# A change to a kernel

A Trainium2 kernel in raw Bass. Each change is traced through the code before it is run; then its result is given, and at the end why.

## The inputs

From the reference program:

~~~python
kernel_name = 'mk_conv_attn_hybrid_d2_conv_nhwc128_r4_942bb1'
~~~

The reference program's inputs, by name, type and shape:

~~~text
x: float32 [16, 56, 56, 32]
L0_conv_norm1_g: float32 [32]
L0_conv_norm1_b: float32 [32]
L0_conv_qkv_w: float32 [96, 32]
L0_conv_qkv_b: float32 [96]
L0_conv_out_w: float32 [32, 32]
L0_conv_out_b: float32 [32]
L0_conv_pe_table: float32 [4, 169]
L0_conv_norm2_g: float32 [32]
L0_conv_norm2_b: float32 [32]
L0_conv_mlp_w1: float32 [128, 32]
L0_conv_mlp_b1: float32 [128]
L0_conv_mlp_w2: float32 [32, 128]
L0_conv_mlp_b2: float32 [32]
L1_attn_Wq: float32 [32, 32]
L1_attn_bq: float32 [32]
L1_attn_Wk: float32 [32, 32]
L1_attn_bk: float32 [32]
L1_attn_Wv: float32 [32, 32]
L1_attn_bv: float32 [32]
L1_ffn_gate_w: float32 [16, 32]
L1_ffn_gate_b: float32 [16]
L1_ffn_weight1: float32 [16, 33, 128]
L1_ffn_weight2: float32 [16, 129, 32]
~~~

## The kernel

This version passes the check below. Parts that the changes do not touch are left out, as marked.

~~~python
from contextlib import ExitStack
import numpy as np
import concourse.bass as bass
from concourse import mybir
F32 = mybir.dt.float32
F16 = mybir.dt.float16
ALU = mybir.AluOpType
ACT = mybir.ActivationFunctionType
AX_X = mybir.AxisListType.X
B, H, W, C = 16, 56, 56, 32
S = H * W
WS, SHIFT, NH = 7, 3, 4
HD = C // NH
HIDDEN = 4 * C
L = WS * WS
GB = 4
G = B // GB
NC = H // WS
CT = WS * W
NU = W // WS // 2
HALO = H + SHIFT
SP = W // 2
PI = S // SP
T = 128
NT = -(-S // T)
TL = S - (NT - 1) * T
KN = 448
NK = S // KN
QC = 4 * T
NQ = -(-S // QC)
E, TOP, EH = 16, 8, 128
DEPTH = 4
LAG = 2
PB = 8
NEG = -3.0e38
VS_REP, VS_FOLD, VS_BV = 1, 5, 6
VS_GN = VS_BV + 2 + 2 * G
VS_STAGE0 = VS_GN + 2
CONST = {}
# ... lines 40 to 44 left out
NCONST = _at
# ... lines 46 to 48 left out
    def put(name, value):
        at, w = CONST[name]
        c[:, at:at + w] = value
# ... lines 52 to 72 left out
def conv_attention_moe(nc, a, cst_d, out):
    ctx = ExitStack()
    with ctx:
        ctx.enter_context(nc.allow_non_contiguous_dma("small weights, token rows"))
        def sb(name, shape, dt=F32):
            return ctx.enter_context(nc.sbuf_tensor(name, shape, dt))
        def sem(name):
            return ctx.enter_context(nc.semaphore(name))
        xa_d = nc.dram_tensor("xa_scratch", (B * C, S), F32, kind="Internal").ap()
        res_d = nc.dram_tensor("res_scratch", (B * C, S), F32, kind="Internal").ap()
# ... lines 83 to 111 left out
        ARENA = 21600
        arena = sb("arena", [128, ARENA])
        at = [0]
        def carve(n, parts=128):
            v = arena[0:parts, at[0]:at[0] + n]
            at[0] += n
            assert at[0] <= ARENA
            return v
# ... lines 120 to 139 left out
        xa = carve(CT)
        rt = carve(CT)
        at[0] = 0
        xr = carve(S, 96)
        q2 = [carve(S // 2).bitcast(F16) for _ in range(2)]
        k2 = [carve(S // 2).bitcast(F16) for _ in range(2)]
        hi = carve(KN).bitcast(F16).rearrange("p (i n) -> p i n", i=2)
        pk = carve(DEPTH * 2 * QC).rearrange("p (i n) -> p i n", i=DEPTH)
        vf = [carve(NT * C).rearrange("p (t n) -> p t n", t=NT) for _ in range(2)]
        ua = carve(QC)
        res = [carve(NT * C).rearrange("p (t c) -> p t c", t=NT) for _ in range(2)]
        mxp = carve(4 * 8).rearrange("p (t n) -> p t n", t=4)
        mq = carve(8)
        rden = carve(8)
        oa = carve(2 * 4 * C).rearrange("p (i t c) -> p i t c", i=2, t=4)
        lnc = carve(NT * C).rearrange("p (t c) -> p t c", t=NT)
        lnq = carve(NT * C).rearrange("p (t c) -> p t c", t=NT)
        lnv = carve(5 * NT).rearrange("p (i t) -> p i t", i=5)
# ... lines 158 to 173 left out
        ps = ctx.enter_context(nc.psum_tensor("ps", [128, 8, 512], F32))
        def cv(name, parts=128, at_=0):
            o, w = CONST[name]
            return cst[at_:at_ + parts, o:o + w]
# ... lines 178 to 197 left out
        att = {n: sem("attn_" + n) for n in (
            "load", "prod", "hi", "vprod", "vcopy", "score1", "mxp", "maxall", "mrow", "mcopy", "score2", "exp",
            "av", "acopy", "out", "rden", "o", "tok", "ln", "ss", "xf", "ring")}
# ... lines 201 to 204 left out
        VB_, PT_, XB, YB, ZB = 2, 3, 5, 6, 7
        x_d = a["x"].rearrange("b h w c -> b (h w) c")
        out_d = out.rearrange("b h w c -> b (h w) c")
        def col(v):
            return v.rearrange("(n o) -> n o", o=1)
        def image(g, row, rows):
            return ximg[:, bass.ds(g * HALO + row, rows), :]
        def tile_rows(t):
            return T if t < NT - 1 else TL
        def chunk_tiles(c):
            return range(4 * c, min(4 * c + 4, NT))
        def chunk_cols(c):
            return min(QC, S - QC * c)
        steps2 = []
        for c in range(NQ - 1):
            for t in range(0, NT - 1, 2):
                steps2.append((c, [(t, 0), (t + 1, QC)], [(T, 0, 2, QC)]))
            steps2.append((c, [(NT - 1, 0)], [(TL, 0, 1, QC)]))
        per = QC // TL
        steps2.append((NQ - 1, [(t, TL * t) for t in range(2 * per)], [(T, 0, 2, QC)]))
        steps2.append((NQ - 1, [(t, TL * (t - 2 * per)) for t in range(2 * per, NT)], [(T, 0, 1, QC), (TL, 1, 1, TL)]))
        NSTEP = len(steps2)
        assert NT == 3 * per + 1 and NSTEP % DEPTH == 0
        first_of = [[x[0] for x in steps2].index(c) for c in range(NQ)]
        last_of = [first_of[c + 1] - 1 for c in range(NQ - 1)] + [NSTEP - 1]
        def sums_at(x):
            y = x - LAG
            k = (y + (NSTEP if y < 0 else 0)) - first_of[steps2[y][0]]
            if k == NT // 2:
                return [y]
            return [y - 1, y] if k % 2 else []
        summed_at = [x + LAG for x in last_of]
        out_at = [x + LAG + 1 for x in last_of]
        over_at = [x + LAG + 2 for x in last_of]
        def chunks_at(when, x):
            return [(c, 0) for c in range(NQ) if when[c] == x] + [(c, 1) for c in range(NQ) if when[c] == x + NSTEP]
        NV = -(-NT // 7)
        FP = NK * NT
        lead = [("proj", n) for n in range(2 * NK)] + [("value", n) for n in range(NV)] + \
               [("max", k) for k in range(NK * 4)]
        jobs = [("max", k) for k in range(NK * 4, FP)] + lead
        NJ = len(jobs)
        def jobs_until(x):
            return min(NJ, NJ * (x + 1) // (NSTEP - 3))
        def jobs_at(x, last):
            part = range(jobs_until(x - 1) if x else 0, jobs_until(x))
            return [(j, *jobs[j]) for j in part if not (last and j >= FP - 28)]
        turn_at = {}
        for c in range(1, NQ):
            need = min(NK * 4 * (c + 1), FP) - 28
            turn_at[min(x for x in range(NSTEP) if jobs_until(x) >= need) + 1] = c
        turn_at[min(x for x in range(NSTEP) if jobs_until(x) >= NJ) + 1] = NQ
        assert all(x <= (first_of + [NSTEP])[c] - 1 for x, c in turn_at.items()) and len(turn_at) == NQ
        LN_AT = 8
        NX = -(-NT // 4)
        weights = 5 + 2 + 9 * GB + 1 + 12 + 2 + PB
        @block.sync
        def _(sp):
            sp.dma_start(cst[:, :], cst_d).then_inc(s_cst, 16)
            count = [0]
            def load(dst, src):
                sp.dma_start(dst, src).then_inc(s_w, 16)
                count[0] += 1
            def load_input(g):
                if g:
                    sp.wait_ge(s_xorder, g)
                sp.dma_start(xin.rearrange("p b n c -> p b (n c)"), x_d[GB * g:GB * (g + 1)].rearrange("b (p n) c -> p b (n c)", p=PI))\
                  .then_inc(s_xin, 16)
# ... lines 273 to 313 left out
            def load_image(b):
                if isinstance(b, int):
                    xa_i, res_i = xa_b[b], res_b[b]
                else:
                    xa_i, res_i = (v[bass.ds(b, 1)].rearrange("o p n -> (o p) n") for v in (xa_b, res_b))
                sp.dma_start(xr[0:C, :], xa_i).then_inc(att["load"], 16)
                sp.dma_start(xr[2 * C:3 * C, :], res_i).then_inc(att["load"], 16)
# ... lines 321 to 337 left out
        def _(pool):
# ... lines 339 to 347 left out
            def subtract(v, u):
                i = u % 2
                pool.wait_ge(conv["max"], v + 1)
                s3 = sc[0:113, i, :].rearrange("p (m k) -> p m k", k=L)
                pool.tensor_tensor(s3, s3, mx[0:113, i, :].rearrange("p (m o) -> p m o", o=1)
                                   .broadcast_to([113, GB * NH, L]), ALU.subtract).then_inc(conv["sub"], 1)
            def probabilities(v, u):
                i = u % 2
                pool.wait_ge(conv["rsum"], v + 1)
                pool.tensor_tensor(pr[0:113, i, :].rearrange("p (m k) -> p m k", k=64)[:, :, 0:L],
                                   ex[0:113, i, :].rearrange("p (m k) -> p m k", k=L),
                                   mx[0:113, 2 + i, :].rearrange("p (m o) -> p m o", o=1)
                                   .broadcast_to([113, GB * NH, L]), ALU.mult).then_inc(conv["prob"], 1)
            def residual(n):
                pool.wait_ge(ln[2]["norm"], n + 1)
                if not (isinstance(n, int) and n == 0):
                    pool.wait_ge(conv["stored"], n * 32)
                pool.tensor_tensor(rt[:, :], t1[:, :], xa[:, :], ALU.add).then_inc(conv["rt"], 1)
            def chunk(it, post=True, pre=True):
                for u in range(NU):
                    v = it * NU + u
                    if u + 1 < NU or pre:
                        probabilities(v + 1, u + 1)
                    if u == 0 and post:
                        residual(it - 2)
                    if u + 2 < NU or pre:
                        subtract(v + 2, u + 2)
# ... lines 375 to 386 left out
            def slot(b):
                return 0 if isinstance(b, int) and b == B - 1 else b + 1
            def tokens(b, p, c):
                k, rows = len(chunk_tiles(c)), tile_rows(4 * c)
                i = (NQ * p + c) % 2
                pool.wait_ge(att["o"], b * NQ + c + 1)
                pool.tensor_tensor(tok[0:rows, bass.ds(slot(b), 1), 4 * c:4 * c + k, :].rearrange("p o t c -> p (o t) c"),
                                   oa[0:rows, i, 0:k, :], res[p][0:rows, 4 * c:4 * c + k, :], ALU.add)\
                    .then_inc(att["tok"], 1)
            def normalize_slot(b):
                k = 0 if isinstance(b, int) and b == B else b
                pool.wait_ge(att["ln"], b * 5 + 5)
                pool.tensor_tensor(lnv[:, 4, :], lnv[:, 3, :], half[:, :], ALU.pow).then_inc(s_pow, 1)
                pool.wait_ge(s_pow, b + 1)
                pool.tensor_tensor(xf[:, :, bass.ds(k, 1), :].rearrange("p t o c -> p (t o) c"), lnc[:, :, :],
                                   lnv[:, 4, :].rearrange("p (t o) -> p t o", o=1).broadcast_to([128, NT, C]),
                                   ALU.mult).then_inc(att["xf"], 1)
            def image_steps(b, p, first=False):
                for x in range(NSTEP):
                    for c, late in chunks_at(out_at, x):
                        if not (late and first):
                            tokens(b - late, (p + late) % 2, c)
                    if x == LN_AT + 12:
                        normalize_slot(b)
# ... lines 411 to 421 left out
        def _(act):
# ... lines 423 to 431 left out
            for g in range(G):
                act.wait_ge(s_xin, 16 * (g + 1))
                if g >= 2:
                    act.wait_ge(s_xt, NK * (g - 1))
                act.activation(xin2[:, g % 2], xin.rearrange("p b n c -> p n b c"), ACT.Copy).then_inc(s_xorder, 1)
            act.wait_ge(s_vec, VS_GN)
            act.activation(gn[:, :, 2], gn[:, :, 1], ACT.Sqrt, bias=cv("eps")[:, 0:1]).then_inc(s_gsd, 1)
            def square(n, k, bank, bias=None):
                act.wait_ge(ln[k]["center"], n + 1)
                if bias is None:
                    act.activation(sq[:, :], ps[:, bank, 0:CT], ACT.Square).then_inc(ln[k]["square"], 1)
                else:
                    act.activation(sq[:, :], ps[:, bank, 0:CT], ACT.Square, bias=bias).then_inc(ln[k]["square"], 1)
            def root(n, k):
                act.wait_ge(ln[k]["var"], n + 1)
                act.activation(sd[:, k, :], ps[:, ZB, 0:CT], ACT.Sqrt, bias=cv("eps")[:, 0:1]).then_inc(ln[k]["std"], 1)
            def exponentials(v, u):
                act.wait_ge(conv["sub"], v + 1)
                act.activation(ex[0:113, u % 2, :], sc[0:113, u % 2, :], ACT.Exp).then_inc(conv["exp"], 1)
            def probs_a(v, u):
                act.wait_ge(conv["ptrans"], 2 * v + 1)
                act.activation(pt[:, u % 2, 0:4 * 113].rearrange("p (n q) -> p n q", q=113),
                               ps[:, PT_, :].rearrange("p (n q) -> p n q", q=128)[:, :, 0:113], ACT.Copy)\
                   .then_inc(conv["pcopy_a"], 1)
            def weighted_copy(v, u):
                act.wait_ge(conv["av"], v + 1)
                at_ = 4 * C * 2 + 2 * L * (u % 2)
                act.activation(oc[:, :].rearrange("p (r w c) -> p w r c", r=WS, c=WS)[:, 2 * u:2 * u + 2],
                               ps[:, VB_, at_:at_ + 2 * L].rearrange("p (w r c) -> p w r c", r=WS, c=WS), ACT.Copy)\
                   .then_inc(conv["oc"], 1)
            def queries(n):
                act.wait_ge(conv["qz"], n * 2 + 1)
                for j in range(GB):
                    act.activation(qz[:, j, :], ps[:, YB, 0:CT], ACT.Identity, bias=bv[:, BQM + j:BQM + j + 1],
                                   scale=bv[:, SQM + j:SQM + j + 1])
            def keys(n):
                act.wait_ge(conv["qz"], n * 2 + 2)
                for h in range(NH):
                    last = act.activation(kz[:, h, :], ps[:, ZB, 0:CT], ACT.Identity, bias=bv[:, BKH + h:BKH + h + 1],
                                          scale=cv("head4")[:, h:h + 1])
                last.then_inc(conv["kz"], 1)
            def gelu(n, j):
                act.wait_ge(conv["hid"], n * GB + j + 1)
                act.activation(gh[:, j, :], ps[:, (XB, XB, XB, YB)[j], 0:CT], ACT.Gelu, bias=bv[:, B1:B1 + 1])\
                   .then_inc(conv["gelu"], 1)
# ... lines 477 to 527 left out
            root(G * NC - 1, 1)
            for j in range(GB):
                gelu(G * NC - 1, j)
            square(G * NC - 1, 2, YB)
            root(G * NC - 1, 2)
            def split_or_copy(b, kind, n, j):
                bank = 4 + j % 2
                if kind == "proj":
                    act.wait_ge(att["prod"], b * (2 * NK) + n + 1)
                    act.activation(hi[0:96, n % 2, :], ps[0:96, bank, 0:KN], ACT.Copy).then_inc(att["hi"], 1)
                elif kind == "value":
                    p = par(b)
                    act.wait_ge(att["vprod"], b * NV + n + 1)
                    k = min(7, NT - 7 * n)
                    if n == NV - 1:
                        k -= 1
                        act.activation(vf[p][0:TL, NT - 1, :], ps[0:TL, bank, 2 * C * k:2 * C * k + C], ACT.Copy)
                    src = ps[:, bank, 0:2 * C * k].rearrange("p (t n) -> p t n", n=2 * C)
                    act.activation(vf[p][:, 7 * n:7 * n + k, :], src[:, :, 0:C], ACT.Copy).then_inc(att["vcopy"], 1)
            def max_row(b, p, c):
                n = chunk_cols(c)
                act.wait_ge(att["mrow"], b * NQ + c + 1)
                act.activation(q2[p][96:97, QC * c:QC * c + n], ps[96:97, 7, 0:n], ACT.Copy).then_inc(att["mcopy"], 1)
            def sums_copy(b, c):
                n = chunk_cols(c)
                act.wait_ge(att["av"], b * NSTEP + last_of[c] + 1)
                act.activation(ua[:, 0:n], ps[:, 6, 0:n], ACT.Copy).then_inc(att["acopy"], 1)
            def image_steps(b, p, first=False, last=False):
                par_of[0] = p
                for x in range(NSTEP):
                    act.wait_ge(att["score2"], b * NSTEP + x + 1)
                    if x >= DEPTH or not first:
                        act.wait_ge(att["av"], b * NSTEP + x - DEPTH + 1)
                    for rows, bank, k, n in steps2[x][2]:
                        e = act.activation(
                            pk[0:rows, x % DEPTH, QC * bank:QC * (bank + k)].rearrange("p (k n) -> p k n", k=k)[:, :, 0:n],
                            ps[0:rows, 2 * (x % 2) + bank:2 * (x % 2) + bank + k, 0:n], ACT.Exp, scale=float(C) ** -0.5)
                    e.then_inc(att["exp"], 1)
                    for j, kind, n in jobs_at(x, last):
                        if kind != "max":
                            split_or_copy(b + 1, kind, n, j + NJ * p)
                    if x in turn_at and not (last and turn_at[x] == NQ):
                        if turn_at[x] == NQ:
                            max_row(b + 1, 1 - p, 0)
                        else:
                            max_row(b, p, turn_at[x])
                    for c, late in chunks_at(summed_at, x):
                        if not (late and first):
                            sums_copy(b - late, c)
            par_of = [1]
            def par(b):
                return 1 - par_of[0]
# ... lines 580 to 591 left out
            for h in range(B // PB):
                for gg in range(2):
# ... lines 594 to 597 left out
                    for n in range(NK):
                        act.wait_ge(moe["logit"], NK * (2 * h + gg) + n + 1)
                        act.activation(lg[64 * gg:64 * gg + 64, KN * n:KN * n + KN], ps[64 * gg:64 * gg + 64, 7, 0:KN],
                                       ACT.Identity, bias=gateb[64 * gg:64 * gg + 64, 0:1]).then_inc(moe["logitc"], 1)
                act.wait_ge(moe["top"], 2 * h + 2)
                act.activation(pe_[:, :], lg[:, :], ACT.Exp, bias=st[:, 0:1], accum_out=st[:, 1:2]).then_inc(moe["exp"], 1)
                for n in range(1, NX, 2):
                    act.wait_ge(moe["mt"], NX * h + n + 1)
# ... lines 606 to 611 left out
        def _(dve):
            steps = [0]
            def step(ins, wait=True):
                steps[0] += 1
                ins.then_inc(s_vec, 1)
                if wait:
                    dve.wait_ge(s_vec, steps[0])
            def bcast(v, n):
                return v.rearrange("p (o c) -> p o c", o=1).broadcast_to([v.shape[0], n, v.shape[1]])
# ... lines 621 to 633 left out
            def mask(name, n):
                return cv(name).rearrange("p (j o) -> p j o", o=1).broadcast_to([128, GB, n])
# ... lines 636 to 687 left out
            def place(n):
                return n // NC, n % NC
            def group_norm(n):
                g, c = place(n)
                mean = gn[:, bass.ds(g, 1), 0]
                rstd = gn[:, bass.ds(g, 1), 3]
                xg3 = xg[:, :].rearrange("p (r c) -> p r c", c=W)
                src = image(g, c * WS, WS)
                dve.tensor_scalar(xg3[:, :, SHIFT:W], src[:, :, 0:W - SHIFT], mean, rstd, ALU.subtract, ALU.mult)
                dve.tensor_scalar(xg3[:, :, 0:SHIFT], src[:, :, W - SHIFT:W], mean, rstd, ALU.subtract, ALU.mult)\
                   .then_inc(conv["xg"], 1)
            def bias_and_max(v, u):
                i = u % 2
                dve.wait_ge(conv["score"], v + 1)
                dve.tensor_tensor(sc[0:113, i, :].rearrange("p (b j n) -> p b j n", b=2, j=2),
                                  ps[0:113, 0:2, 0:2 * NH * L].rearrange("p b (j n) -> p b j n", j=2),
                                  relb[0:113, :, :].rearrange("p (b j h) k -> p b j (h k)", b=1, j=1)
                                  .broadcast_to([113, 2, 2, NH * L]), ALU.add).then_inc(conv["bias"], 1)
                dve.wait_ge(conv["bias"], v + 1)
                dve.tensor_reduce(mx[0:113, i, :], sc[0:113, i, :].rearrange("p (m k) -> p m k", k=L), AX_X, ALU.max)\
                   .then_inc(conv["max"], 1)
            def sums(v, u):
                i = u % 2
                dve.wait_ge(conv["exp"], v + 1)
                dve.tensor_reduce(mx[0:113, 2 + i, :], ex[0:113, i, :].rearrange("p (m k) -> p m k", k=L), AX_X, ALU.add)\
                   .then_inc(conv["sum"], 1)
                dve.wait_ge(conv["sum"], v + 1)
                dve.reciprocal(mx[0:113, 2 + i, :], mx[0:113, 2 + i, :]).then_inc(conv["rsum"], 1)
            def probs_b(v, u):
                dve.wait_ge(conv["ptrans"], 2 * v + 2)
                dve.tensor_copy(pt[:, u % 2, 4 * 113:8 * 113].rearrange("p (n q) -> p n q", q=113),
                                ps[:, PT_ + 1, :].rearrange("p (n q) -> p n q", q=128)[:, :, 0:113])\
                   .then_inc(conv["pcopy_b"], 1)
            def values_copy(v, u):
                dve.wait_ge(conv["vprod"], v + 1)
                dve.tensor_tensor(vs[0:113, u % 2, :].rearrange("p (m a c) -> p m a c", a=2, c=C),
                                  ps[0:113, VB_, 0:2 * GB * C].rearrange("p (m a c) -> p m a c", a=1, c=C)
                                  .broadcast_to([113, 2 * GB, 2, C]),
                                  cv("vhead", 113).rearrange("p (m a c) -> p m a c", m=1, a=2)
                                  .broadcast_to([113, 2 * GB, 2, C]), ALU.mult).then_inc(conv["vcopy"], 1)
            def normalize(n, k, bank, dst):
                dve.wait_ge(ln[k]["std"], n + 1)
                dve.reciprocal(rs[:, k, :], sd[:, k, :]).then_inc(ln[k]["rstd"], 1)
# ... lines 731 to 733 left out
                    def rows(v):
                        return v.rearrange("p (r w c) -> p r w c", r=WS, c=WS)
# ... lines 736 to 742 left out
            def attention_norm(n):
                if not (isinstance(n, int) and n == 0):
                    dve.wait_ge(conv["stored"], n * 32)
                normalize(n, 2, YB, xa[:, :])
            def skip_connection(n):
                g, c = place(n)
                if not (isinstance(n, int) and n == 0):
                    dve.wait_ge(conv["rt"], n)
                dve.wait_ge(conv["y"], n + 1)
                dve.scalar_tensor_tensor(t1[:, :], ps[:, ZB, 0:CT], pv[:, M2B:M2B + 1],
                                         image(g, c * WS + SHIFT, WS).rearrange("p r c -> p (r c)"), ALU.add, ALU.add)\
                   .then_inc(conv["t1"], 1)
# ... lines 755 to 805 left out
            dve.memset(xr[32:33, :], 1.0)
            for p in range(2):
                dve.memset(vf[p][:, NT - 1, :], 0.0)
                last = dve.memset(k2[p][96:97, :], 1.0)
            last.then_inc(s_clear2, 1)
            def consume(b, p, kind, n, j, done):
                bank = 4 + j % 2
                if kind == "proj":
                    dst, m = (q2[p], "lo_q") if n < NK else (k2[p], "lo_k")
                    cols = slice(KN * (n % NK), KN * (n % NK) + KN)
                    dve.wait_ge(att["hi"], b * (2 * NK) + n + 1)
                    dve.scalar_tensor_tensor(dst[0:96, cols], hi[0:96, n % 2, :], cv(m, 96), ps[0:96, bank, 0:KN],
                                             ALU.mult, ALU.add).then_inc(att["ring"], 1)
                elif kind == "value":
                    dve.wait_ge(att["vcopy"], b * NV + n + 1)
                    k = min(7, NT - 7 * n)
                    if n == NV - 1:
                        k -= 1
                        dve.tensor_copy(res[p][0:TL, NT - 1, :], ps[0:TL, bank, 2 * C * k + C:2 * C * (k + 1)])
                    dve.tensor_copy(res[p][:, 7 * n:7 * n + k, :],
                                    ps[:, bank, 0:2 * C * k].rearrange("p (t n) -> p t n", n=2 * C)[:, :, C:2 * C])\
                       .then_inc(att["ring"], 1)
                else:
                    t, m = n // NK, n % NK
                    c = t // 4
                    rows, i = tile_rows(t), t % 4
                    dve.wait_ge(att["score1"], b * FP + n + 1)
                    dve.tensor_reduce(mxp[0:rows, i, m:m + 1], ps[0:rows, bank, 0:KN], AX_X, ALU.max)\
                       .then_inc(att["ring"], 1)
                    if m == NK - 1:
                        dve.wait_ge(att["ring"], done)
                        at_ = 4 * ((NQ * p + c) % 2) + i
                        dve.tensor_reduce(mq[0:rows, at_:at_ + 1], mxp[0:rows, i, 0:NK], AX_X, ALU.max)\
                           .then_inc(att["maxall"], 1)
            def weighted(b, p, c):
                k, rows = len(chunk_tiles(c)), tile_rows(4 * c)
                i = (NQ * p + c) % 2
                o4 = ps[0:rows, 6, 0:(C + 1) * k].rearrange("p (t n) -> p t n", n=C + 1)
                dve.wait_ge(att["out"], b * NQ + c + 1)
                if not (isinstance(b, int) and b == 0 and c < 2):
                    dve.wait_ge(att["tok"], b * NQ + c - 1)
                dve.reciprocal(rden[0:rows, 0:k], o4[:, :, C]).then_inc(att["rden"], 1)
                dve.wait_ge(att["rden"], b * NQ + c + 1)
                rd = rden[0:rows, 0:k].rearrange("p (t o) -> p t o", o=1).broadcast_to([rows, k, C])
                dve.tensor_tensor(oa[0:rows, i, 0:k, :], o4[:, :, 0:C], rd, ALU.mult).then_inc(att["o"], 1)
            def center_slot(b, part):
                k = 0 if isinstance(b, int) and b == B else b
                tb = tok[:, bass.ds(k, 1), :, :].rearrange("p o t c -> p (o t) c")
                if part == 0:
                    if not (isinstance(b, int) and b == 0):
                        dve.wait_ge(att["tok"], b * NQ)
                        dve.wait_ge(att["xf"], b)
                    dve.tensor_reduce(lnv[:, 0, :], tb, AX_X, ALU.add).then_inc(att["ln"], 1)
                elif part == 1:
                    dve.wait_ge(att["ln"], b * 5 + 1)
                    dve.tensor_scalar(lnv[:, 1, :], lnv[:, 0, :], 1.0 / C, None, ALU.mult).then_inc(att["ln"], 1)
                elif part == 2:
                    dve.wait_ge(att["ln"], b * 5 + 2)
                    dve.tensor_tensor(lnc[:, :, :], tb, lnv[:, 1, :].rearrange("p (t o) -> p t o", o=1)
                                      .broadcast_to([128, NT, C]), ALU.subtract).then_inc(att["ln"], 1)
                elif part == 3:
                    dve.wait_ge(att["ln"], b * 5 + 3)
                    dve.tensor_tensor(lnq[:, :, :], lnc[:, :, :], lnc[:, :, :], ALU.mult).then_inc(att["ln"], 1)
                elif part == 4:
                    dve.wait_ge(att["ln"], b * 5 + 4)
                    dve.tensor_reduce(lnv[:, 2, :], lnq[:, :, :], AX_X, ALU.add).then_inc(att["ss"], 1)
                else:
                    dve.wait_ge(att["ss"], b + 1)
                    dve.tensor_scalar(lnv[:, 3, :], lnv[:, 2, :], 1.0 / C, 1e-5, ALU.mult, ALU.add)\
                       .then_inc(att["ln"], 1)
            def image_steps(b, p, first=False, last=False):
                for x in range(NSTEP):
                    for c, late in chunks_at(over_at, x):
                        if not (late and first):
                            weighted(b - late, (p + late) % 2, c)
                    for j, kind, n in jobs_at(x, last):
                        ahead = j >= FP - 28
                        consume(b + 1 if ahead else b, 1 - p if ahead else p, kind, n, j + NJ * p,
                                b * NJ + len(lead) + j + 1)
                    if LN_AT <= x < LN_AT + 12 and (x - LN_AT) % 2 == 0:
                        center_slot(b, (x - LN_AT) // 2)
            for j, (kind, n) in enumerate(lead):
                consume(0, 0, kind, n, j, j + 1)
            image_steps(0, 0, first=True)
            with dve.Fori(0, B // 2 - 1) as i:
# ... lines 891 to 902 left out
            def mwait(ins):
                mstep[0] += 1
                ins.then_inc(moe["mk"], 1)
                dve.wait_ge(moe["mk"], mstep[0])
            for h in range(B // PB):
                for gg in range(2):
                    for n in range(0, NX, 2):
                        dve.wait_ge(moe["xft"], NX * (2 * h + gg) + n + 1)
                        dve.tensor_copy(xft[:, QC * n:QC * n + chunk_cols(n)], ps[:, n, 0:chunk_cols(n)])\
                           .then_inc(moe["xftc_v"], 1)
                dve.wait_ge(moe["logitc"], 2 * NK * (h + 1))
                dve.max(m8[:, :], lg[:, :]).then_inc(moe["top"], 1)
                dve.wait_ge(moe["top"], 2 * h + 1)
                dve.tensor_scalar(st[:, 0:1], m8[:, 0:1], -1.0, None, ALU.mult).then_inc(moe["top"], 1)
                mwait(dve.match_replace(mk[:, :], m8[:, :], lg[:, :], NEG))
                mwait(dve.tensor_tensor(mk[:, :], lg[:, :], mk[:, :], ALU.not_equal))
                dve.wait_ge(moe["exp"], h + 1)
                mwait(dve.reciprocal(st[:, 2:3], st[:, 1:2]))
                mwait(dve.scalar_tensor_tensor(mk[:, :], pe_[:, :], st[:, 2:3], mk[:, :], ALU.mult, ALU.mult))
# ... lines 922 to 946 left out
        def _(pe):
            def ident(n):
                return cv("ident", n)[:, 0:n]
# ... lines 950 to 962 left out
            pe.matmul(ps[:, 4, 3:4], wp[:, 256:384], bv[:, BV:BV + 1], start=True, stop=False)
            pe.matmul(ps[:, 4, 3:4], cv("center"), pv[:, OB:OB + 1], start=False, stop=True).then_inc(s_wb, 1)
            pe.wait_ge(s_vec, VS_BV + 1)
            for g in range(G):
                pe.wait_ge(s_xorder, g + 1)
                for n in range(NK):
                    if g:
                        pe.wait_ge(s_xe, NK * (g - 1) + n + 1)
                    for j in range(4):
                        k = 4 * n + j
# ... lines 973 to 976 left out
            def variance(n, k):
                pe.wait_ge(ln[k]["square"], n + 1)
                pe.matmul(ps[:, ZB, 0:CT], cv("mean"), sq[:, :], start=True, stop=True).then_inc(ln[k]["var"], 1)
            def scores(v, u):
                if not (isinstance(v, int) and v == 0):
                    pe.wait_ge(conv["bias"], v)
                for hf in range(2):
                    w = slice(L * (2 * u + hf), L * (2 * u + hf + 1))
                    for j in range(GB):
                        last = pe.matmul(ps[64 * hf:64 * hf + L, j // 2, NH * L * (j % 2):NH * L * (j % 2 + 1)],
                                         qz[:, j, w], kz[:, :, w], start=True, stop=True)
                last.then_inc(conv["score"], 1)
            def values(v, u, p):
                if not (isinstance(v, int) and v < 2):
                    pe.wait_ge(conv["oc"], v - 1)
                elif v == 1:
                    pe.wait_ge(conv["vcopy"], 1)
                for hf in range(2):
                    w = slice(L * (2 * u + hf), L * (2 * u + hf + 1))
                    for hh in range(2):
                        last = pe.matmul(ps[64 * hh:64 * hh + L, VB_, 128 * hf:128 * hf + 128], xn[:, p, w],
                                         wp[:, 384:512], start=True, stop=True)
                last.then_inc(conv["vprod"], 1)
            def transposes(v, u):
                i = u % 2
                pe.wait_ge(conv["prob"], v + 1)
                for k in range(2):
                    if not (isinstance(v, int) and v == 0):
                        pe.wait_ge(conv[("pcopy_a", "pcopy_b")[k]], v)
                    for n in range(4):
                        m = 4 * k + n
                        last = pe.transpose(ps[:, PT_ + k, 128 * n:128 * n + 113], pr[0:113, i, 128 * m:128 * m + 128],
                                            ident(113))
                    last.then_inc(conv["ptrans"], 1)
# ... lines 1011 to 1025 left out
            def out_projection(n):
                pe.wait_ge(conv["oc"], n * NU + NU)
                pe.matmul(ps[:, XB, 0:CT], wp[:, 256:384], oc[:, :], start=True, stop=True).then_inc(ln[1]["center"], 1)
            def hidden(n, j):
                pe.wait_ge(ln[1]["norm"], n + 1)
                if j in (1, 2):
                    pe.wait_ge(conv["gelu"], n * GB + j)
                pe.matmul(ps[:, (XB, XB, XB, YB)[j], 0:CT], w1f[:, j, :], xn2[:, :], start=True, stop=True)\
                  .then_inc(conv["hid"], 1)
            def mlp_out(n):
                for j in range(GB):
                    pe.wait_ge(conv["gelu"], n * GB + j + 1)
                    last = pe.matmul(ps[C * j:C * (j + 1), ZB, 0:CT], w2t[:, :], gh[:, j, :], start=True, stop=True)
                last.then_inc(conv["y"], 1)
            def center_window(n):
                pe.wait_ge(conv["xg"], n + 1)
                pe.matmul(ps[:, YB, 0:CT], cv("center"), xg[:, :], start=True, stop=True).then_inc(ln[0]["center"], 1)
            def center_sum(n):
                pe.wait_ge(conv["t1"], n + 1)
                pe.matmul(ps[:, YB, 0:CT], cv("center"), t1[:, :], start=True, stop=True).then_inc(ln[2]["center"], 1)
            def project(n, p):
                pe.wait_ge(ln[0]["norm"], n + 1)
                pe.matmul(ps[:, YB, 0:CT], wp[:, 0:128], xn[:, p, :], start=True, stop=True).then_inc(conv["qz"], 1)
                pe.matmul(ps[:, ZB, 0:CT], wp[:, 128:256], xn[:, p, :], start=True, stop=True).then_inc(conv["qz"], 1)
# ... lines 1050 to 1123 left out
                hidden(n, j)
            mlp_out(n)
            center_sum(n)
            variance(n, 2)
            pe.wait_ge(ln[2]["norm"], G * NC)
            def produce(b, p, kind, n, j, done):
                bank = 4 + j % 2
                if not (isinstance(done, int) and done <= 0):
                    pe.wait_ge(att["ring"], done)
                if kind == "proj":
                    if n == 0:
                        pe.wait_ge(att["load"], b * 32 + 32)
                    w = wqr if n < NK else wkr
                    pe.matmul(ps[0:96, bank, 0:KN], w[:, :, :].rearrange("p r c -> p (r c)"),
                              xr[:, KN * (n % NK):KN * (n % NK) + KN], start=True, stop=True).then_inc(att["prod"], 1)
                elif kind == "value":
                    for t in range(7 * n, min(7 * n + 7, NT)):
                        rows = tile_rows(t)
                        last = pe.matmul(ps[0:rows, bank, 2 * C * (t % 7):2 * C * (t % 7 + 1)], xr[:, T * t:T * t + rows],
                                         wva[:, :], start=True, stop=True)
                    last.then_inc(att["vprod"], 1)
                else:
                    t, m = n // NK, n % NK
                    rows = tile_rows(t)
                    pe.matmul(ps[0:rows, bank, 0:KN], q2[p][0:96, T * t:T * t + rows], k2[p][0:96, KN * m:KN * m + KN],
                              start=True, stop=True).then_inc(att["score1"], 1)
            def max_row(b, p, c):
                pe.wait_ge(att["maxall"], b * NT + chunk_tiles(c)[-1] + 1)
                if not (isinstance(b, int) and b == 0 and c == 0):
                    pe.wait_ge(att["mcopy"], b * NQ + c)
                for t in chunk_tiles(c):
                    rows, i = tile_rows(t), t % 4
                    at_ = 4 * ((NQ * p + c) % 2) + i
                    last = pe.matmul(ps[96:97, 7, T * i:T * i + rows], mq[:, at_:at_ + 1], cv("negident")[:, 0:rows],
                                     start=True, stop=True)
                last.then_inc(att["mrow"], 1)
            def second_pass(b, p, x):
                c, tiles, _ = steps2[x]
                n = chunk_cols(c)
                if x == first_of[c]:
                    pe.wait_ge(att["mcopy"], b * NQ + c + 1)
                if not (isinstance(b, int) and b == 0 and x < 2):
                    pe.wait_ge(att["exp"], b * NSTEP + x - 1)
                for t, at_ in tiles:
                    rows = tile_rows(t)
                    last = pe.matmul(ps[0:rows, 2 * (x % 2) + at_ // QC, at_ % QC:at_ % QC + n],
                                     k2[p][0:97, T * t:T * t + rows], q2[p][0:97, QC * c:QC * c + n], start=True, stop=True)
                    if t == tiles[-1][0]:
                        last.then_inc(att["score2"], 1)
                    yield t
            def key_sums(b, p, x):
                c, tiles, _ = steps2[x]
                n = chunk_cols(c)
                pe.wait_ge(att["exp"], b * NSTEP + x + 1)
                if x == first_of[c] and not (isinstance(b, int) and b == 0 and c == 0):
                    pe.wait_ge(att["o"], b * NQ + c)
                for t, at_ in tiles:
                    parts = 4 if t == NT - 1 and n == QC else 1
                    w = n // parts
                    for h in range(parts):
                        g = h if parts > 1 else t % 4
                        last = pe.matmul(ps[C * g:C * (g + 1), 6, w * h:w * h + w], vf[p][:, t, :],
                                         pk[:, x % DEPTH, at_ + w * h:at_ + w * h + w],
                                         start=(t < 4), stop=(t >= NT - 4), skip_group_check=True)
                last.then_inc(att["av"], 1)
            def out_values(b, c):
                pe.wait_ge(att["acopy"], b * NQ + c + 1)
                for q in chunk_tiles(c):
                    rows, i = tile_rows(q), q % 4
                    last = pe.matmul(ps[0:rows, 6, (C + 1) * i:(C + 1) * (i + 1)], ua[:, T * i:T * i + rows], wvo[:, :],
                                     start=True, stop=True)
                last.then_inc(att["out"], 1)
            def step_rest(b, p, x, first=False):
                for c, late in chunks_at(out_at, x):
                    if not (late and first):
                        out_values(b - late, c)
                for y in sums_at(x):
                    if y >= 0:
                        key_sums(b, p, y)
                    elif not first:
                        key_sums(b - 1, 1 - p, y + NSTEP)
            def image_steps(b, p, first=False, last=False):
                for x in range(NSTEP):
                    scores = second_pass(b, p, x)
                    next(scores)
                    for j, kind, n in jobs_at(x, last):
                        ahead = j >= FP - 28
                        produce(b + 1 if ahead else b, 1 - p if ahead else p, kind, n, j + NJ * p,
                                b * NJ + len(lead) + j - 1)
                        next(scores, None)
                    for _ in scores:
                        pass
                    if x in turn_at and not (last and turn_at[x] == NQ):
                        if turn_at[x] == NQ:
                            max_row(b + 1, 1 - p, 0)
                        else:
                            max_row(b, p, turn_at[x])
                    step_rest(b, p, x, first)
            pe.wait_ge(s_clear2, 1)
            for j, (kind, n) in enumerate(lead):
                produce(0, 0, kind, n, j, j - 1)
            max_row(0, 0, 0)
            image_steps(0, 0, first=True)
            with pe.Fori(0, B // 2 - 1) as i:
                image_steps(i * 2 + 1, 1)
                image_steps(i * 2 + 2, 0)
            image_steps(B - 1, 1, last=True)
# ... lines 1231 to 1238 left out
            for h in range(B // PB):
                for gg in range(2):
# ... lines 1241 to 1243 left out
                    for n in range(NX):
                        if gg:
                            pe.wait_ge(moe["xftc_v"], 4 * g)
                            pe.wait_ge(moe["xftc_a"], 3 * g)
                            pe.wait_ge(moe["logitc"], NK * g)
                        for t in chunk_tiles(n):
                            rows = tile_rows(t)
# ... lines 1251 to 1255 left out
                    for n in range(NK):
                        pe.wait_ge(moe["logitc"], NK * g + n)
                        pe.matmul(ps[64 * gg:64 * gg + 64, 7, 0:KN], wgate[:, :, :].rearrange("p j e -> p (j e)"),
                                  xft[:, KN * n:KN * n + KN], start=True, stop=True).then_inc(moe["logit"], 1)
                pe.wait_ge(moe["mk"], 4 * (h + 1))
                for n in range(NX):
# ... lines 1262 to 1267 left out
                pe.wait_ge(moe["mtc_a"], 3 * (h + 1))
                pe.wait_ge(moe["logitc"], 2 * NK * (h + 1))
                for gg in range(2):
                    g = 2 * h + gg
# ... lines 1272 to 1296 left out
_INS = ["x", "L0_conv_norm1_g", "L0_conv_norm1_b", "L0_conv_qkv_w", "L0_conv_qkv_b", "L0_conv_out_w", "L0_conv_out_b",
# ... lines 1298 to 1300 left out
def kernel(**inputs):
# ... lines 1302 to 1305 left out
    for name in _INS:
        v = np.ascontiguousarray(inputs[name])
        arrays[f"in_{name}"] = v
        args[name] = nc.dram_tensor(f"in_{name}", v.shape, mybir.dt.from_np(v.dtype), kind="ExternalInput").ap()
    arrays["constants"] = shape_constants()
    cst = nc.dram_tensor("constants", (128, NCONST), F32, kind="ExternalInput").ap()
    out = nc.dram_tensor("result", (B, H, W, C), F32, kind="ExternalOutput").ap()
# ... lines 1313 to 1316 left out
~~~

## The check

Each version is built for the chip and then run in the instruction-level simulator with its race detector on. The run must end, and the outputs must be finite and agree with the reference within bounds. A version can fail by a data race, a semaphore race, a deadlock, NaN or inf, wrong values, a read of memory that it has not written, or a refusal by the build. The simulator fills memory that was never written with NaN and refuses most reads of bytes that still belong to an earlier tile. The race detector takes semaphore waits and drains, with what follows from them, as order. Queue order serves between TensorE's matmuls and transposes, except in the row-tile case below; on another engine it does not order a compute instruction's write after an earlier compute instruction's read, whatever the distance. It also counts as data races, when nothing orders them, two engines on one PSUM bank and 32-partition quadrant, reads included; two matmuls from different row tiles of one tiling mode into one bank and quadrant; and two Pool instructions in which different Q7 cores both read or both write the same 16 partitions, the cores being counted from each operand's start partition. A wait on an engine's compute instruction covers its earlier compute instructions. Most reads of SBUF or PSUM bytes last written under another tensor's name are refused, padding included.

## Change 1, to the kernel above

~~~diff
--- before.py
+++ after.py
@@ -143,12 +143,12 @@
         xr = carve(S, 96)
         q2 = [carve(S // 2).bitcast(F16) for _ in range(2)]
         k2 = [carve(S // 2).bitcast(F16) for _ in range(2)]
-        hi = carve(KN).bitcast(F16).rearrange("p (i n) -> p i n", i=2)
+        hi = carve(3 * KN // 2).bitcast(F16).rearrange("p (i n) -> p i n", i=3)
         pk = carve(DEPTH * 2 * QC).rearrange("p (i n) -> p i n", i=DEPTH)
         vf = [carve(NT * C).rearrange("p (t n) -> p t n", t=NT) for _ in range(2)]
         ua = carve(QC)
         res = [carve(NT * C).rearrange("p (t c) -> p t c", t=NT) for _ in range(2)]
-        mxp = carve(4 * 8).rearrange("p (t n) -> p t n", t=4)
+        mxp = carve(5 * 8).rearrange("p (t n) -> p t n", t=5)
         mq = carve(8)
         rden = carve(8)
         oa = carve(2 * 4 * C).rearrange("p (i t c) -> p i t c", i=2, t=4)
@@ -224,6 +224,15 @@
         steps2.append((NQ - 1, [(t, TL * t) for t in range(2 * per)], [(T, 0, 2, QC)]))
         steps2.append((NQ - 1, [(t, TL * (t - 2 * per)) for t in range(2 * per, NT)], [(T, 0, 1, QC), (TL, 1, 1, TL)]))
         NSTEP = len(steps2)
+        SB = 3
+        units, NUNIT = [], 0
+        for c, tiles, blocks in steps2:
+            units.append([])
+            for rows, bank, k, n in blocks:
+                for m in range(bank, bank + k):
+                    units[-1].append((NUNIT, m, rows, chunk_cols(c) if c < NQ - 1 else n,
+                                      [(t, at_) for t, at_ in tiles if at_ // QC == m]))
+                    NUNIT += 1
         assert NT == 3 * per + 1 and NSTEP % DEPTH == 0
         first_of = [[x[0] for x in steps2].index(c) for c in range(NQ)]
         last_of = [first_of[c + 1] - 1 for c in range(NQ - 1)] + [NSTEP - 1]
@@ -240,18 +249,29 @@
             return [(c, 0) for c in range(NQ) if when[c] == x] + [(c, 1) for c in range(NQ) if when[c] == x + NSTEP]
         NV = -(-NT // 7)
         FP = NK * NT
+        EARLY = 14
         lead = [("proj", n) for n in range(2 * NK)] + [("value", n) for n in range(NV)] + \
                [("max", k) for k in range(NK * 4)]
-        jobs = [("max", k) for k in range(NK * 4, FP)] + lead
+        jobs = [(0, "max", k) for k in range(NK * 4, FP)]
+        fresh = [x for x in lead if x[0] != "max"]
+        for i, x in enumerate(fresh):
+            jobs.insert(EARLY + (NK * (NT - 4) - EARLY) * i // len(fresh) + i, (1, *x))
+        jobs += [(1, "max", k) for k in range(NK * 4)]
         NJ = len(jobs)
         def jobs_until(x):
             return min(NJ, NJ * (x + 1) // (NSTEP - 3))
         def jobs_at(x, last):
             part = range(jobs_until(x - 1) if x else 0, jobs_until(x))
-            return [(j, *jobs[j]) for j in part if not (last and j >= FP - 28)]
+            if last:
+                return [(sum(1 - y[0] for y in jobs[:j]), *jobs[j]) for j in part if not jobs[j][0]]
+            return [(j, *jobs[j]) for j in part]
+        JB = (4, 5, 3)
+        def turn(j, total, banks=3):
+            m = j % banks
+            return m, (j - banks + 1 if j >= banks else -((total - 1 - m) % banks))
         turn_at = {}
         for c in range(1, NQ):
-            need = min(NK * 4 * (c + 1), FP) - 28
+            need = jobs.index((0, "max", min(NK * 4 * (c + 1), FP) - 1)) + 1
             turn_at[min(x for x in range(NSTEP) if jobs_until(x) >= need) + 1] = c
         turn_at[min(x for x in range(NSTEP) if jobs_until(x) >= NJ) + 1] = NQ
         assert all(x <= (first_of + [NSTEP])[c] - 1 for x, c in turn_at.items()) and len(turn_at) == NQ
@@ -531,10 +551,10 @@
             square(G * NC - 1, 2, YB)
             root(G * NC - 1, 2)
             def split_or_copy(b, kind, n, j):
-                bank = 4 + j % 2
+                bank = JB[j % 3]
                 if kind == "proj":
                     act.wait_ge(att["prod"], b * (2 * NK) + n + 1)
-                    act.activation(hi[0:96, n % 2, :], ps[0:96, bank, 0:KN], ACT.Copy).then_inc(att["hi"], 1)
+                    act.activation(hi[0:96, n % 3, :], ps[0:96, bank, 0:KN], ACT.Copy).then_inc(att["hi"], 1)
                 elif kind == "value":
                     p = par(b)
                     act.wait_ge(att["vprod"], b * NV + n + 1)
@@ -555,17 +575,15 @@
             def image_steps(b, p, first=False, last=False):
                 par_of[0] = p
                 for x in range(NSTEP):
-                    act.wait_ge(att["score2"], b * NSTEP + x + 1)
                     if x >= DEPTH or not first:
                         act.wait_ge(att["av"], b * NSTEP + x - DEPTH + 1)
-                    for rows, bank, k, n in steps2[x][2]:
-                        e = act.activation(
-                            pk[0:rows, x % DEPTH, QC * bank:QC * (bank + k)].rearrange("p (k n) -> p k n", k=k)[:, :, 0:n],
-                            ps[0:rows, 2 * (x % 2) + bank:2 * (x % 2) + bank + k, 0:n], ACT.Exp, scale=float(C) ** -0.5)
-                    e.then_inc(att["exp"], 1)
-                    for j, kind, n in jobs_at(x, last):
+                    for w, m, rows, n, _ in units[x]:
+                        act.wait_ge(att["score2"], b * NUNIT + w + 1)
+                        act.activation(pk[0:rows, x % DEPTH, QC * m:QC * m + n], ps[0:rows, w % SB, 0:n], ACT.Exp,
+                                       scale=float(C) ** -0.5).then_inc(att["exp"], 1)
+                    for j, ahead, kind, n in jobs_at(x, last):
                         if kind != "max":
-                            split_or_copy(b + 1, kind, n, j + NJ * p)
+                            split_or_copy(b + ahead, kind, n, j)
                     if x in turn_at and not (last and turn_at[x] == NQ):
                         if turn_at[x] == NQ:
                             max_row(b + 1, 1 - p, 0)
@@ -809,12 +827,12 @@
                 last = dve.memset(k2[p][96:97, :], 1.0)
             last.then_inc(s_clear2, 1)
             def consume(b, p, kind, n, j, done):
-                bank = 4 + j % 2
+                bank = JB[j % 3]
                 if kind == "proj":
                     dst, m = (q2[p], "lo_q") if n < NK else (k2[p], "lo_k")
                     cols = slice(KN * (n % NK), KN * (n % NK) + KN)
                     dve.wait_ge(att["hi"], b * (2 * NK) + n + 1)
-                    dve.scalar_tensor_tensor(dst[0:96, cols], hi[0:96, n % 2, :], cv(m, 96), ps[0:96, bank, 0:KN],
+                    dve.scalar_tensor_tensor(dst[0:96, cols], hi[0:96, n % 3, :], cv(m, 96), ps[0:96, bank, 0:KN],
                                              ALU.mult, ALU.add).then_inc(att["ring"], 1)
                 elif kind == "value":
                     dve.wait_ge(att["vcopy"], b * NV + n + 1)
@@ -830,12 +848,12 @@
                     c = t // 4
                     rows, i = tile_rows(t), t % 4
                     dve.wait_ge(att["score1"], b * FP + n + 1)
-                    dve.tensor_reduce(mxp[0:rows, i, m:m + 1], ps[0:rows, bank, 0:KN], AX_X, ALU.max)\
+                    dve.tensor_reduce(mxp[0:rows, t % 5, m:m + 1], ps[0:rows, bank, 0:KN], AX_X, ALU.max)\
                        .then_inc(att["ring"], 1)
                     if m == NK - 1:
                         dve.wait_ge(att["ring"], done)
                         at_ = 4 * ((NQ * p + c) % 2) + i
-                        dve.tensor_reduce(mq[0:rows, at_:at_ + 1], mxp[0:rows, i, 0:NK], AX_X, ALU.max)\
+                        dve.tensor_reduce(mq[0:rows, at_:at_ + 1], mxp[0:rows, t % 5, 0:NK], AX_X, ALU.max)\
                            .then_inc(att["maxall"], 1)
             def weighted(b, p, c):
                 k, rows = len(chunk_tiles(c)), tile_rows(4 * c)
@@ -878,10 +896,8 @@
                     for c, late in chunks_at(over_at, x):
                         if not (late and first):
                             weighted(b - late, (p + late) % 2, c)
-                    for j, kind, n in jobs_at(x, last):
-                        ahead = j >= FP - 28
-                        consume(b + 1 if ahead else b, 1 - p if ahead else p, kind, n, j + NJ * p,
-                                b * NJ + len(lead) + j + 1)
+                    for j, ahead, kind, n in jobs_at(x, last):
+                        consume(b + ahead, (p + ahead) % 2, kind, n, j, b * NJ + len(lead) + j + 1)
                     if LN_AT <= x < LN_AT + 12 and (x - LN_AT) % 2 == 0:
                         center_slot(b, (x - LN_AT) // 2)
             for j, (kind, n) in enumerate(lead):
@@ -1127,7 +1143,7 @@
             variance(n, 2)
             pe.wait_ge(ln[2]["norm"], G * NC)
             def produce(b, p, kind, n, j, done):
-                bank = 4 + j % 2
+                bank = JB[j % 3]
                 if not (isinstance(done, int) and done <= 0):
                     pe.wait_ge(att["ring"], done)
                 if kind == "proj":
@@ -1162,19 +1178,22 @@
                 n = chunk_cols(c)
                 if x == first_of[c]:
                     pe.wait_ge(att["mcopy"], b * NQ + c + 1)
-                if not (isinstance(b, int) and b == 0 and x < 2):
-                    pe.wait_ge(att["exp"], b * NSTEP + x - 1)
-                for t, at_ in tiles:
-                    rows = tile_rows(t)
-                    last = pe.matmul(ps[0:rows, 2 * (x % 2) + at_ // QC, at_ % QC:at_ % QC + n],
-                                     k2[p][0:97, T * t:T * t + rows], q2[p][0:97, QC * c:QC * c + n], start=True, stop=True)
-                    if t == tiles[-1][0]:
-                        last.then_inc(att["score2"], 1)
-                    yield t
+                for w, m, rows, n, mine in units[x]:
+                    bank, done = turn(w, NUNIT, SB)
+                    if not (isinstance(b, int) and b == 0 and done <= 0):
+                        pe.wait_ge(att["exp"], b * NUNIT + done)
+                    for t, at_ in mine:
+                        rows = tile_rows(t)
+                        last = pe.matmul(ps[0:rows, bank, at_ % QC:at_ % QC + chunk_cols(c)],
+                                         k2[p][0:97, T * t:T * t + rows], q2[p][0:97, QC * c:QC * c + chunk_cols(c)],
+                                         start=True, stop=True)
+                        if t == mine[-1][0]:
+                            last.then_inc(att["score2"], 1)
+                        yield t
             def key_sums(b, p, x):
                 c, tiles, _ = steps2[x]
                 n = chunk_cols(c)
-                pe.wait_ge(att["exp"], b * NSTEP + x + 1)
+                pe.wait_ge(att["exp"], b * NUNIT + units[x][-1][0] + 1)
                 if x == first_of[c] and not (isinstance(b, int) and b == 0 and c == 0):
                     pe.wait_ge(att["o"], b * NQ + c)
                 for t, at_ in tiles:
@@ -1206,10 +1225,9 @@
                 for x in range(NSTEP):
                     scores = second_pass(b, p, x)
                     next(scores)
-                    for j, kind, n in jobs_at(x, last):
-                        ahead = j >= FP - 28
-                        produce(b + 1 if ahead else b, 1 - p if ahead else p, kind, n, j + NJ * p,
-                                b * NJ + len(lead) + j - 1)
+                    for j, ahead, kind, n in jobs_at(x, last):
+                        done = turn(j, len(lead) if isinstance(b, int) and b == 0 else NJ)[1]
+                        produce(b + ahead, (p + ahead) % 2, kind, n, j, b * NJ + len(lead) + done)
                         next(scores, None)
                     for _ in scores:
                         pass
@@ -1221,7 +1239,7 @@
                     step_rest(b, p, x, first)
             pe.wait_ge(s_clear2, 1)
             for j, (kind, n) in enumerate(lead):
-                produce(0, 0, kind, n, j, j - 1)
+                produce(0, 0, kind, n, j, j - 2)
             max_row(0, 0, 0)
             image_steps(0, 0, first=True)
             with pe.Fori(0, B // 2 - 1) as i:
~~~

### Trace

1. The hunks in order.
- `hi` grows to 3 slots and `mxp` to 5.
- `SB`, `units` and `NUNIT` are new: one unit per PSUM bank of scores.
- `jobs` now interleaves 18 proj/value jobs of the next image, each with an `ahead` flag. `JB=(4,5,3)` and `turn` are new, and `turn_at` takes its need from `jobs.index`.
- ACT: the job bank and hi slot change. Exp runs per unit, with `score2` and `exp` counted in units.
- DVE: job bank, hi slot, `mxp` slot `t % 5` and ring counts change.
- PE: job bank, `second_pass` by unit on banks 0-2, the `key_sums` exp count, and produce waits through `turn`. The lead waits on `j - 2`.

2. Space. xr, q2 and k2 take 9408 words, hi 672 (10080), pk 4096 (14176), vf 1600, ua 512, res 1600 (17888). Then mxp 40, mq 8, rden 8, oa 256, lnc and lnq 1600, lnv 125 give 19925 of 21600. Growth is 232 words. Carves in lines 158 to 173 are not shown, so the total cannot be formed.

3. Units. NT=25, NQ=7, and six chunks have 13 steps each plus 2, so NSTEP=80. NUNIT = 6*25+2+2 = 154. Step 12 gives one unit (rows 64, n 512). Step 78 gives tiles 0-7 and 8-15, each 512 columns. Step 79 gives tiles 16-23 (128 rows, 512) and tile 24 (64 rows, 64 columns, at_ 512, m=1). What is exponentiated equals what is written.

4. Can PE overwrite a score bank still being read? `turn(w,154,3)` gives w-2 for w>=3, so exp of unit w-3 is done. Across images, w=0 gives -(153%3)=0, and unit 153 is on bank 0. w=1 gives -(152%3)=-2, so units through 151 (bank 1) are done. w=2 gives -(151%3)=-1, so through 152 (bank 2). For b=0 the first three skip; their banks were last used in the conv stage, which the ln[2] norm wait covers. `pe.wait_ge(att["exp"], b * NUNIT + done)` closes it.

5. pk. ACT waits av >= 80b+x-3, so key sums of step x-4 have read slot x%4. `key_sums` waits for the step's last unit, e.g. 80's predecessor step 79 gives 154(b+1). Tile 24 leaves pk rows 64-127 stale, but those bytes were written by full steps (slot 0 in step 8, slot 3 in step 75), so they are finite, and vf is zeroed there.

6. Jobs. Inserts land at 14, 22, 30, 39, 47, 55, 64, 72, 81, 89, 97, 106, 114, 123, 131, 139, 148, 156; the next image's maxima start at 165; NJ=193. At most 3 jobs fall in a step. Order within each kind is unchanged, so prod, vprod and score1 counts still match.

7. Does the `turn_at` assertion hold? c=1: max 55 has rank 27 with two inserts before it, index 29, need 30. 193(x+1)//77>=30 gives x=11, turn 12, limit 12. c=2: index 61, need 62, turn 25, limit 25. c=3: need 94, turn 38, limit 38. c=4: need 126, turn 51, limit 51. c=5: need 158, turn 64, limit 64. c=6: need 165, turn 66, limit 77. c=7: turn 77, limit 79. It holds, tightly, with seven distinct keys.

8. Job banks. Lead job 3 waits ring>=1, job 0's bank. Image 0: total 46 gives 0, -2, -1 for j=0,1,2; lead jobs 45, 43, 44 sit on JB index 0, 1, 2, so ring 46, 44, 45 suffices. With total 193 the residues are 192%3=0, 191%3=2, 190%3=1, the same pattern. The last image renumbers j identically on PE and DVE. Bank 3 was read by `probs_a` in the conv stage; ACT's later root precedes the norm that PE awaits, so it closes. Score banks no longer include 3.

9. hi. Proj n overwrites slot n%3, read by proj n-3. In the lead PE waits ring >= n-2 before proj n, so DVE has finished that read, and ACT follows through prod. Interleaved proj jobs are farther apart.

10. Are projections written before maxima and scores read them? Lead job 18 waits ring>=16, past proj 13. In an image the last proj is at 123 and the first next-image max at 165, waiting for local job 162. Closed.

11. Do early projections destroy q2/k2 still in use? Image b+1 writes parity 1-p from about step 5. Its last readers are `second_pass` of b-1, earlier on PE. DVE writes only after hi, which follows prod; PE matmuls complete in program order, as the Trainium skill says (TensorE page). ACT writes only row 96, disjoint from 0-95. vf: value jobs begin at index 131, about step 52, and the b-1 key sums end by about step 1. res: the Pool tokens of b-1 are awaited by `dve.wait_ge(att["tok"], b * NQ)` at step 8. All close.

12. xr. Produce still waits `att["load"], b * 32 + 32`. The sync waits before reloading are in left-out lines; xr's readers remain proj and value matmuls in the same order.

13. mxp and mq. Tile 24 is slot 4 and next tile 0 is slot 0, last used by tile 20, over 28 jobs earlier; the score1 wait follows a PE ring wait that covers the old read. With four slots tiles 24 and 0 would have collided. mq: next tile 0's final reduce is job 171 and shares its half with chunk 5, whose `max_row` is issued at step 64, after job 161; job 171 falls in step 68. Score1 orders it.

14. Deadlock? A job waits on job j-3, always in an earlier step. That consume needs ACT's work of that step, whose scores PE has finished and whose av wait is for step x-4, already summed by PE. `weighted` needs `out_values` issued one step before. Max rows need maxall from jobs of earlier steps. No cycle appears.

15. No fault was found. The riskiest new access is reuse of three shared score banks across images, closed by `turn`. The remaining doubt is hidden sync lines, hidden carves and stage boundaries. The forecast is a pass.

Verdict before the run: it passes the check (chance of passing: 87 in 100).

### Result

The version passed the check.

## Why change 1 passed

A near version failed with a data race:

~~~text
RaceCondition: Single-core race (core 0)
WRITE(arena) without proper synchronization with prior op READ(arena) which is DVE instruction #1423, but this WRITE is only synchronized with DVE instructions through #1422.
Prior Instruction I-5397 : DVE TensorReduce wait:S[attn_ring]>=211 out=[dt.float32@arena_set+17920:[[21600, 64], [1, 1]]] in=[dt.float32@arena_set+17888:[[21600, 64], [1, 7]]] op=AluOpType.max axis=AxisListType.X  update:S[attn_maxall]++1
Current Instruction I-5399 : DVE TensorReduce wait:S[attn_score1]>=176 out=[dt.float32@arena_set+17888:[[21600, 128], [1, 1]]] in=[dt.float32@ps_set+2048:[[4096, 128], [1, 448]]] op=AluOpType.max axis=AxisListType.X  update:S[attn_ring]++1
~~~

From that version to this one:

~~~diff
--- before.py
+++ after.py
@@ -149,5 +149,5 @@
         ua = carve(QC)
         res = [carve(NT * C).rearrange("p (t c) -> p t c", t=NT) for _ in range(2)]
-        mxp = carve(4 * 8).rearrange("p (t n) -> p t n", t=4)
+        mxp = carve(5 * 8).rearrange("p (t n) -> p t n", t=5)
         mq = carve(8)
         rden = carve(8)
@@ -849,10 +849,10 @@
                     rows, i = tile_rows(t), t % 4
                     dve.wait_ge(att["score1"], b * FP + n + 1)
-                    dve.tensor_reduce(mxp[0:rows, i, m:m + 1], ps[0:rows, bank, 0:KN], AX_X, ALU.max)\
+                    dve.tensor_reduce(mxp[0:rows, t % 5, m:m + 1], ps[0:rows, bank, 0:KN], AX_X, ALU.max)\
                        .then_inc(att["ring"], 1)
                     if m == NK - 1:
                         dve.wait_ge(att["ring"], done)
                         at_ = 4 * ((NQ * p + c) % 2) + i
-                        dve.tensor_reduce(mq[0:rows, at_:at_ + 1], mxp[0:rows, i, 0:NK], AX_X, ALU.max)\
+                        dve.tensor_reduce(mq[0:rows, at_:at_ + 1], mxp[0:rows, t % 5, 0:NK], AX_X, ALU.max)\
                            .then_inc(att["maxall"], 1)
             def weighted(b, p, c):
~~~

The easiest place to break is the seam between images. The new `jobs` order puts the next image's `("max", 0)` at job 165, straight after tile 24's last maximum at job 164. In the original order, 18 proj and value jobs stood between them.

The near version's message shows the cost. With `i = t % 4`, tiles 24 and 0 share slot 0. The final reduce of tile 24 (64 rows, `attn_ring>=211`, which is 0 + 46 + 164 + 1) reads the slot at 17888. The next image's first maximum (`attn_score1>=176`, 175 + 0 + 1) writes 17888. Its waits reach only #1422, and the read is #1423. By the check's stated rule, DVE queue order does not order a write after an earlier read.

Here `mxp[0:rows, t % 5, m:m + 1]` puts tile 24 in slot 4 and tile 0 in slot 0. Slot 0 was last read at job 133, tile 20's final reduce. Before job 165 the tensor engine waits for ring through job 162. A wait on an engine's compute instruction covers its earlier compute instructions, so `score1` carries that read to the write.

The three-bank rings also close across images: 46, 193 and 154 all leave remainder 1 modulo 3, which `turn` takes into account.

On a chip. No chip run of this version is shown, and a pass in the simulator leaves that open.

The trace in hindsight. The forecast was right. Step 13 decided it: it gave slot 4 to tile 24, named the four-slot collision that the near version's message shows, and found the ring and score1 chain that closes the five-slot case. The distance it gives as "over 28 jobs earlier" recounts to 32, jobs 133 to 165. Step 15 ranked the shared score banks as riskiest, while the only run that failed did so at `mxp`; step 4 closes those banks correctly. Steps 2 and 12 rested on left-out carves and sync lines. The pass settles those doubts for the simulator check: the arena fits and the `xr` reload is ordered.

To carry over. When jobs are reordered so that work which separated two uses of a rotating buffer moves elsewhere, recount the slots at the seam between rounds. A count of 25 tiles over 4 slots puts the last and the first tile in one slot, and queue order on the Vector engine does not order that write after the read under this check.
